# A change to a kernel

A Trainium2 kernel in raw Bass. Each change is traced through the code before it is run; then its result is given, and at the end why.

## The inputs

From the reference program:

~~~python
kernel_name = 'mk_xattn_ffn_d1_seqx_r4_39b0d5'
~~~

The reference program's inputs, by name, type and shape:

~~~text
x: float32 [2, 1024, 256]
ctx_1024: float32 [2, 64, 256]
fside_BxS2_0: float32 [2, 64]
L0_xattn_in_proj_weight: float32 [768, 256]
L0_xattn_in_proj_bias: float32 [768]
L0_xattn_out_proj_weight: float32 [256, 256]
L0_xattn_out_proj_bias: float32 [256]
L0_ffn_gate_w: float32 [8, 256]
L0_ffn_expert_bias: float32 [8]
L0_ffn_w1: float32 [8, 256, 704]
L0_ffn_w2: float32 [8, 704, 256]
L0_ffn_w3: float32 [8, 256, 704]
~~~

## The kernel

This version passes the check below. Parts that the changes do not touch are left out, as marked.

~~~python
from contextlib import ExitStack
import concourse.bass as bass
from concourse import mybir
ALU = mybir.AluOpType
ACT = mybir.ActivationFunctionType
F32 = mybir.dt.float32
F16 = mybir.dt.float16
I32 = mybir.dt.int32
AX = mybir.AxisListType
P = 128
LN_EPS = 1e-5
TINY = 1.2e-38
def xattn_moe(nc, x, ctx_in, abundance, w_in, b_in, w_out, b_out, gate_w, expert_bias, w1, w2, w3, out):
    B, N, D = x.shape
# ... lines 15 to 17 left out
    E, _, F = w1.shape
    KD = D // P
    KF = (F + P - 1) // P
    FL = F - (KF - 1) * P
    UT = N // P
    T = B * UT
    TOK = B * N
    SL = H * S2
    HS = SL // 2
    TOPK = 2
    J = (TOK * TOPK + E * (P - 1)) // P
    NOUT = HD + 1
    W13 = KD * F
    W2H = KF // 2 * D
    HALF = W13 + W2H
    WE = 2 * HALF
    FH = F // 2
    XR = D + E
    assert B == 2 and KD == 2 and E == 8 and UT == 8 and KF == 6 and FL == P // 2
    with ExitStack() as stack:
        def sb(name, shape, dt=F32):
            return stack.enter_context(nc.sbuf_tensor(name, shape, dt))
        def sem(name):
            return stack.enter_context(nc.semaphore(name))
        table = nc.dram_tensor("table", [TOK, XR], F32, kind="Internal").ap()
        acc = nc.dram_tensor("acc", [TOK + P, D], F32, kind="Internal").ap()
        table_v = table.rearrange("(b u p) d -> b u p d", b=B, p=P)
        acc_v = acc[0:TOK, :].rearrange("(b u p) d -> b u p d", b=B, p=P)
        w_hi = sb("w_hi", [P, E * WE], F16)
        w_lo = sb("w_lo", [P, E * WE], F16)
        ARENA = T * D + B * KD * SL
        arena = sb("arena", [P, ARENA])
        stage = [[sb(f"stage_w13_{i}", [P, W13]) for i in range(2)], [sb(f"stage_w2_{i}", [P, W2H]) for i in range(2)]]
        class Region:
            def __init__(self, base, start=0):
                self.base, self.at = base, start
            def __call__(self, cols, dt=F32):
                words = cols if dt != F16 else (cols + 1) // 2
                assert self.at + words <= self.base.shape[-1], (self.at, words)
                a = self.base[:, self.at:self.at + words]
                self.at += words
                return a if dt == F32 else a.bitcast(dt)
        take = Region(arena)
        xs = take(T * D).rearrange("p (t d) -> p t d", t=T)
        a_hi = [take(KD * SL, F16).rearrange("p (k n) -> p k n", k=KD) for _ in range(B)]
        a_lo = [take(KD * SL, F16).rearrange("p (k n) -> p k n", k=KD) for _ in range(B)]
        take = Region(w_hi[:, (E - 1) * WE:E * WE].bitcast(F32))
        prob = [take(SL) for _ in range(2)]
        take = Region(w_lo[:, (E - 1) * WE:E * WE].bitcast(F32))
        probT = [take(SL) for _ in range(2)]
        xn = [sb(f"xn{i}", [P, D]) for i in range(2)]
# ... lines 69 to 74 stand in the diff
        take = Region(arena, T * D)
        rank_w = take(T * E * E).rearrange("p (t e f) -> p t e f", t=T, e=E)
        pick = take(T * TOPK * E).rearrange("p (t k e) -> p t k e", t=T, k=TOPK)
        chosen = take(T * TOPK * E).rearrange("p (t k e) -> p t k e", t=T, k=TOPK)
        tile_cmp = take(J * E).rearrange("p (j e) -> p j e", j=J)
        r_small = [take(T * E).rearrange("p (t e) -> p t e", t=T) for _ in range(5)]
        tile_oh = take(J * E).rearrange("p (j e) -> p j e", j=J)
        ee_w = take(E * E).rearrange("p (e f) -> p e f", e=E)
        n_tiles, first_tile, last_tile = take(E), take(E), take(E)
        tile_exp, slot_tok, slot_pad = take(J), take(J), take(J)
        tile_off, idx_get, idx_put = (take(J).bitcast(I32) for _ in range(3))
        pos_k, pos_b, pos_a = (take(T * TOPK).rearrange("p (t k) -> p t k", k=TOPK) for _ in range(3))
        t_max, t_sum = take(T), take(T)
        pos_i = take(T * TOPK).bitcast(I32).rearrange("p (t k) -> p t k", k=TOPK)
        silu_warm = take(1)
        EARLY = T - 4
        take = Region(arena)
        LC = (KF - 1) * P
        hid = [take(KF * P) for _ in range(2)]
        sil = [take(F) for _ in range(2)]
        hT_hi = [take(KF * P, F16) for _ in range(2)]
        hT_lo = [take(LC, F16) for _ in range(2)]
        y_sb = [take(D) for _ in range(2)]
        gx = [take(XR) for _ in range(2)]
        gT_hi = [take(KD * P, F16) for _ in range(2)]
        gT_lo = [take(KD * P, F16) for _ in range(2)]
        assert take.at <= T * D + T * E * E + 2 * T * TOPK * E + J * E
        score_w = sb("score_w", [P, E])
        slot_score = [sb(f"slot_score{i}", [P, 1]) for i in range(2)]
        get_now = [sb(f"get_now{i}", [P, 1], I32) for i in range(2)]
        put_now = [sb(f"put_now{i}", [P, 1], I32) for i in range(2)]
        ident = sb("ident", [P, P])
        ones16 = sb("ones16", [P, P], F16)
        shares16 = sb("shares16", [P, P], F16)
        key_diag = sb("key_diag", [P, S2], F16)
        low_rows = sb("low_rows", [P, 1])
# ... lines 111 to 117 stand in the diff
        tile_edge = sb("tile_edge", [P, E, T])
        gateT = sb("gateT", [P, KD, E])
        woT = sb("woT", [P, KD, D])
        v_blk = sb("v_blk", [P, B, 8, 2 * NOUT])
        beta = sb("beta", [P, B, SL], F16)
        bo16 = sb("bo16", [P, D], F16)
        ebias = sb("ebias", [P, E])
        take = Region(w_hi[:, 3 * WE:(E - 1) * WE].bitcast(F32))
# ... lines 126 to 130 left out
        k_blk = [take(B * HS).rearrange("p (b n) -> p b n", b=B) for _ in range(2)]
# ... lines 132 to 139 left out
        take = Region(w_lo[:, 3 * WE:(E - 1) * WE].bitcast(F32))
# ... lines 141 to 146 left out
        bias16 = take(B * H, F16)
# ... lines 148 to 161 left out
        xT_hi = [sb(f"xThi{i}", [P, KD * P], F16) for i in range(2)]
        xT_lo = [sb(f"xTlo{i}", [P, KD * P], F16) for i in range(2)]
# ... lines 164 to 169 left out
        sel16 = sb("sel16", [P, T, E], F16)
# ... lines 171 to 178 left out
        names = """consts ctx_load wkv_load wq_load wo_load row_loads bo_load eb_load x_load0 x_load1 w_loads00 w_loads01 w_loads10 w_loads11 xn2_st0 xn2_st1 x2_st0 x2_st1 score_st zero_st
            cols_ps cols_sb ctxT_ps ctx_sb wkT_ps wkT_sb wvT_ps wvT_sb woT_ps woT_sb gT_ps gT_sb kT_ps kT_sb kblk0 kblk1
            v_ps v_sb a_ps a_hi_s a_lo_s ab_floor ab_mask_s ab_log_s bq_s bias_ps prep_dve bias_parts beta_s bo_s
            ln1_stats ln1_mv ln1_rstd ln1_rstd_b xn_ready xt_ps xt_hi xt_lo s_ps smax ssub p_exp pt_ps pt_sb
            o_ps o_recip o_norm ot_ps ot_sb attn_ps x2_ready ln2_stats ln2_mv ln2_rstd xn2_ready
            x2t_ps x2t_sb logit_ps logit_sb whi wlo
            route exp_in exp_out silu_table scores_in selected prefix_ps oneh_ready slots_ps get_ready put_ready experts_ready
# ... lines 186 to 192 left out
        def back(u, par, k):
            return u + (par - k) // 2, (par - k) % 2
        def attention_steps(eng, step):
            for t in range(6):
                step(t // 2, t % 2, t)
            with eng.Fori(3, UT - 1) as u:
                step(u, 0, None)
# ... lines 200 to 236 stand in the diff
            for j in range(3):
                step(j, j % 2)
            with eng.Fori(1, (J - 3) // 2) as v:
                step(2 * v + 1, 1)
                step(2 * v + 2, 0)
            for j in range(J - 2, J + 1):
                step(j, j % 2)
        def carry(eng):
            eng.sem_inc(s["carried_dve" if eng.engine == nc.vector.engine else "carried_pool"], 1)
        def rsqrt(eng, r, v, ve, w, w2, chain, base):
# ... lines 247 to 251 left out
            def scalar_op(*operands):
                if not isinstance(base, int):
# ... lines 254 to 256 left out
            scalar_op(r.bitcast(I32), ve.bitcast(I32), -0.5, float(0x5F3759DF), ALU.mult, ALU.add)
            go(eng.tensor_tensor(w, r, r, ALU.mult))
            go(eng.tensor_tensor(w, w, ve, ALU.mult))
            scalar_op(w2, w, 0.375, -1.25, ALU.mult, ALU.add)
            go(eng.tensor_tensor(w2, w2, w, ALU.mult))
            scalar_op(w2, w2, 1.875, None, ALU.add)
            go(eng.tensor_tensor(r, r, w2, ALU.mult))
            go(eng.tensor_tensor(w, r, r, ALU.mult))
            go(eng.tensor_tensor(w, w, ve, ALU.mult))
            scalar_op(w2, w, -0.5, 1.5, ALU.mult, ALU.add)
            go(eng.tensor_tensor(r, r, w2, ALU.mult))
            assert n[0] == RSQRT_OPS
# ... lines 269 to 272 left out
        assert J % 2 == 1
        block = stack.enter_context(nc.Block())
        @block.sync
        def _(sp):
            sp.dma_start(ctx_n, ctx_in.rearrange("b s d -> (b s) d")).then_inc(s["ctx_load"], 16)
            w_in_v = w_in.rearrange("(r p) d -> p r d", p=P)
            sp.dma_start(prep[:, 2:6, :], w_in_v[:, 2:6, :]).then_inc(s["wkv_load"], 16)
            sp.dma_start(prep[:, 0:2, :], w_in_v[:, 0:2, :]).then_inc(s["wq_load"], 16)
            sp.dma_start(wo_n, w_out.rearrange("(r p) d -> p r d", p=P)).then_inc(s["wo_load"], 16)
# ... lines 282 to 303 stand in the diff
                             src[c0:c0 + full * P, :].rearrange("(c p) d -> p c d", p=P)).then_inc(loaded, 16)
                c0 += full * P
                for r in range(2):
                    rows = c0 + r * FL if g == 0 else c0
                    sp.dma_start(dst[r * FL:(r + 1) * FL, full * D:W2H], src[rows:rows + FL, :]).then_inc(loaded, 16)
            for n in range(AHEAD):
                load(n)
            sp.wait_ge(s["consts"], N_CONST_EARLY)
            sp.dma_start(acc[TOK:TOK + P, :], zero_rows).then_inc(s["zero_st"], 16)
# ... lines 313 to 324 stand in the diff
                if here(t, 2):
                    bu, bt = u - 1, 2 * u + par - 2
                    if t is None:
                        acc_d = acc_v[par, bass.ds(bu, 1)].rearrange("u p d -> p (u d)")
                        x_s = xs[:, bass.ds(bt, 1), :].rearrange("p u d -> p (u d)")
                    else:
                        acc_d, x_s = acc_v[par, bu], xs[:, bt, :]
                    sp.wait_ge(s["x2_ready"], bt + 1)
                    sp.dma_start(acc_d, x_s).then_inc(x2_st[par], 16)
                if here(t, 3):
                    bu, bp = back(u, par, 3)
                    bt = 2 * bu + bp
                    if t is None:
                        tab_d = table_v[bp, bass.ds(bu, 1), :, 0:D].rearrange("u p d -> p (u d)")
                    else:
                        tab_d = table_v[bp, bu, :, 0:D]
# ... lines 341 to 347 stand in the diff
                sp.dma_start(table_v[b, :, :, D:XR].rearrange("u p e -> p u e"),
                             r_small[0][:, b:T:2, :]).then_inc(s["score_st"], 16)
            sp.wait_ge(s["put_done"], 16 * J)
            sp.dma_start(out.rearrange("b n d -> (b n) d"), acc[0:TOK, :]).then_inc(s["copied"], 16)
            sp.wait_ge(s["copied"], 16)
        @block.gpsimd
        def _(pool):
            n_c = [0]
            def const(ins):
                n_c[0] += 1
                ins.then_inc(s["consts"], 1)
                pool.wait_ge(s["consts"], n_c[0])
            const(pool.memset(ident[:, :], 0.0))
            const(pool.affine_select(out=ident[:, :], in_=ident[:, :], compare_op=ALU.not_equal, fill=1.0, base=0,
                                     pattern=[[-1, P]], channel_multiplier=1))
            const(pool.memset(ones_row[:, :], 1.0))
            const(pool.memset(ones16[:, :], 1.0))
            const(pool.memset(before_half[:, :], 0.5))
            const(pool.affine_select(out=before_half[:, :], in_=before_half[:, :], compare_op=ALU.is_gt, fill=0.0, base=0,
                                     pattern=[[1, P]], channel_multiplier=-1))
            const(pool.memset(head_mask[:, :], 1.0))
            const(pool.affine_select(out=head_mask[:, :], in_=head_mask[:, :], compare_op=ALU.is_ge, fill=0.0,
                                     base=0, pattern=[[-HD, 8]], channel_multiplier=1))
            const(pool.affine_select(out=head_mask[:, :], in_=head_mask[:, :], compare_op=ALU.is_ge, fill=0.0,
                                     base=HD - 1, pattern=[[HD, 8]], channel_multiplier=-1))
            const(pool.memset(key_diag[:, :], 0.0))
            for half in range(2):
                const(pool.affine_select(out=key_diag[:, :], in_=key_diag[:, :], compare_op=ALU.not_equal, fill=1.0,
                                         base=-half * S2, pattern=[[-1, S2]], channel_multiplier=1))
            const(pool.memset(low_rows[:, :], -1.0))
            const(pool.memset(low_rows[0:S2, :], 0.0))
            const(pool.memset(shares16[:, :], 2.0 / P))
            const(pool.memset(v_blk[:, :, :, :], 0.0))
            const(pool.memset(zero_rows[:, :], 0.0))
            assert n_c[0] == N_CONST_EARLY
            pool.wait_ge(s["kT_sb"], 2)
            for c in range(2):
                pool.tensor_tensor(k_blk[c][:, 1, :].rearrange("p (h s) -> p h s", h=8),
                                   kT[:, c, 1, 0:1, :].broadcast_to([P, 8, S2]),
# ... lines 387 to 393 stand in the diff
                const(pool.iota(tok_id[:, b:T:2], pattern=[[P, UT]], base=b * N + 1, channel_multiplier=1,
                                allow_small_or_imprecise_dtypes=True))
            const(pool.memset(lower[:, :, :], 1.0))
            const(pool.affine_select(out=lower[:, :, :], in_=lower[:, :, :], compare_op=ALU.is_gt, fill=0.0, base=0,
                                     pattern=[[1, E], [-1, E]], channel_multiplier=0))
            const(pool.memset(tie[:, :, :], -TINY))
            const(pool.affine_select(out=tie[:, :, :], in_=tie[:, :, :], compare_op=ALU.is_gt, fill=0.0, base=0,
                                     pattern=[[1, E], [-1, E]], channel_multiplier=0))
            const(pool.iota(tile_edge[:, :, :], pattern=[[0, E], [P, T]], base=0, channel_multiplier=0,
                            allow_small_or_imprecise_dtypes=True))
            assert n_c[0] == N_CONST
            pool.wait_ge(s["bias_parts"], 1)
            for b in range(B):
                pool.tensor_tensor(beta[:, b, :].rearrange("p (h s) -> p h s", h=H),
                                   bias16[:, b * H:(b + 1) * H, None].broadcast_to([P, H, S2]),
                                   key_diag[:, None, :].broadcast_to([P, H, S2]), ALU.mult).then_inc(s["beta_s"], 1)
            def weights_low(number, staged, cols):
# ... lines 411 to 417 stand in the diff
            def step(u, par, t):
                tt = 2 * u + par
                if t == 1:
                    pool.wait_ge(s["ln1_mv"], T)
                    rsqrt(pool, rs_all[:, FIRST:T], mv_all[:, FIRST:T, 1], rsw1[:, 0:REST],
                          rsw1[:, REST:2 * REST], rsw1[:, 2 * REST:3 * REST], "ln1_rstd_b", 0)
                if here(t, 3):
                    bt = tt - 3
# ... lines 426 to 438 stand in the diff
                pool.wait_ge(x2_st[b], 16 * UT)
                pool.wait_ge(xn2_st[b], 16 * UT)
            pool.wait_ge(s["score_st"], 16 * B)
            pool.wait_ge(s["get_ready"], 1)
            def gather(j, par, dyn):
                col = bass.ds(j, 1) if dyn else slice(j, j + 1)
                pool.tensor_copy(get_now[par][:, :], idx_get[:, col]).then_inc(s["get_idx"], 1)
                pool.wait_ge(s["get_idx"], j + 1)
                carry(pool)
                pool.indirect_dma_start(out=gx[par], out_offset=None, in_=table[:, :],
                                        in_offset=bass.IndirectOffsetOnAxis(ap=get_now[par][:, 0:1], axis=0))\
# ... lines 450 to 453 left out
            def step(j, par):
                static = isinstance(j, int)
                if not static or j + 2 < J:
# ... lines 457 to 459 left out
                if not static or j >= 1:
                    q = 1 - par
                    col = slice(j - 1, j) if static else bass.ds(j - 1, 1)
# ... lines 463 to 468 left out
                    pool.indirect_dma_start(out=acc[:, :],
                                            out_offset=bass.IndirectOffsetOnAxis(ap=put_now[q][:, 0:1], axis=0),
# ... lines 471 to 474 left out
        def _(act):
            act.dma_start(rows6[0:4, :], b_in[0:4 * P].rearrange("(r p) -> r p", p=P)).then_inc(s["row_loads"], 16)
            for r in range(2):
                act.dma_start(rows6[4:6, r * S2:(r + 1) * S2], abundance).then_inc(s["row_loads"], 16)
            act.dma_start(gate_n[:, :], gate_w).then_inc(s["row_loads"], 16)
            act.dma_start(bv_row[:, :], b_in[2 * D:3 * D].rearrange("(a n) -> a n", a=1)).then_inc(s["row_loads"], 16)
            act.dma_start(bo_all[:, :], b_out.rearrange("(a n) -> a n", a=1).broadcast_to([P, D]))\
# ... lines 482 to 494 stand in the diff
            act.activation(wkT, sc_ps[0][:, 0:KD * D].rearrange("p (k n) -> p k n", k=KD), ACT.Copy).then_inc(s["wkT_sb"], 1)
            act.wait_ge(s["wvT_ps"], 1)
            act.activation(wvT, sc_ps[0][:, 512:512 + KD * D].rearrange("p (k n) -> p k n", k=KD), ACT.Copy)\
                .then_inc(s["wvT_sb"], 1)
            act.wait_ge(s["woT_ps"], 1)
            act.activation(woT[:, :, :], pt_ps2[:, 0:2 * D].rearrange("p (k n) -> p k n", k=2), ACT.Copy)\
                .then_inc(s["woT_sb"], 1)
            for b in range(B):
                act.wait_ge(s["v_ps"], b + 1)
                act.wait_ge(s["ab_mask_s"], 1)
                for r in range(2):
                    rows = slice(r * S2, (r + 1) * S2)
# ... lines 507 to 509 left out
                    act.activation(v_blk[rows, b, :, r * NOUT + HD:(r + 1) * NOUT],
                                   ab_mask[rows, b:b + 1, None].broadcast_to([S2, 8, 1]), ACT.Copy).then_inc(s["v_sb"], 1)
            for n in range(8):
                b, c, k = n // 4, n // 2 % 2, n % 2
                act.wait_ge(s["a_ps"], n + 1)
                act.activation(a_hi[b][:, k, c * HS:(c + 1) * HS], a_bank(n), ACT.Copy).then_inc(s["a_hi_s"], 1)
            def tokens_high(tt, par, static):
# ... lines 517 to 519 left out
                act.activation(xT_hi[par][:, :], bk6[:, 0:KD * P], ACT.Copy).then_inc(s["xt_hi"], 1)
            for n in range(2):
                piece_high(n)
            tokens_high(0, 0, True)
            def step(u, par, t):
# ... lines 525 to 531 left out
                if t == 0:
                    for n in range(2, 4):
                        piece_high(n)
                if here(t, -1):
                    tokens_high(tt + 1, 1 - par, t is not None)
                if here(t, 4):
                    bt = tt - 4
                    act.wait_ge(s["x2t_ps"], bt + 1)
# ... lines 540 to 549 stand in the diff
                    if t is None or bt >= 1:
                        act.wait_ge(s["attn_ps"], bt)
                    act.activation(oT[:, :], bk6[:, KD * P:2 * KD * P], ACT.Copy).then_inc(s["ot_sb"], 1)
                if here(t, 1):
                    bt = tt - 1
                    for c in range(2):
# ... lines 556 to 568 stand in the diff
                act.wait_ge(s["gt_ps"], j + 1)
                if not isinstance(j, int) or j >= 2:
                    act.wait_ge(s["h_ps"], 2 * (j - 1))
                act.activation(gT_hi[par], bk6[:, 0:KD * P], ACT.Copy).then_inc(s["gt_hi"], 1)
            rows_high(0, 0)
            def step(j, par):
                static = isinstance(j, int)
                if not static or j < J:
# ... lines 577 to 581 left out
                    if not static or j + 1 < J:
# ... lines 583 to 586 left out
                    act.activation(hT_hi[par], hT_ps, ACT.Copy).then_inc(s["ht_hi"], 1)
            expert_steps(act, step)
        @block.vector
        def _(dve):
# ... lines 591 to 601 left out
            for c in range(2):
                dve.tensor_scalar(bq_blk[:, c, :], head_mask[:, :], bias_qk[:, c:c + 1], None, ALU.mult)\
                    .then_inc(s["bq_s"], 1)
            dve.wait_ge(s["ctxT_ps"], 1)
            for k in range(KD):
                dve.tensor_copy(ctxD[:, k],
                                bk6[:, k * P:(k + 1) * P].rearrange("p (b s) -> p b s", b=B)[:, :, None, :]
                                .broadcast_to([P, B, 2, S2])).then_inc(s["ctx_sb"], 1)
            dve.wait_ge(s["gT_ps"], 1)
            dve.tensor_copy(gateT[:, :, :], bk7[:, 0:KD * E].rearrange("p (k e) -> p k e", k=KD)).then_inc(s["gT_sb"], 1)
            for c in range(2):
                dve.wait_ge(s["kT_ps"], c + 1)
                dve.tensor_scalar(kT[:, c].rearrange("p b r s -> p (b r s)"), sc_ps[1][:, c * 512:c * 512 + B * P],
                                  bias_qk[:, 2 + c:3 + c], HD ** -0.5, ALU.add, ALU.mult).then_inc(s["kT_sb"], 1)
            dve.wait_ge(s["kT_sb"], 2)
            for c in range(2):
                dve.tensor_tensor(k_blk[c][:, 0, :].rearrange("p (h s) -> p h s", h=8),
                                  kT[:, c, 0, 0:1, :].broadcast_to([P, 8, S2]),
                                  head_mask[:, :, None].broadcast_to([P, 8, S2]), ALU.mult).then_inc(s["kblk0"], 1)
            dve.wait_ge(s["bias_ps"], 1)
            dve.wait_ge(s["ab_log_s"], 1)
            link(dve.tensor_tensor(bias_sum.rearrange("p (b n) -> p b n", b=B),
                                   bk6[:, 0:B * H].rearrange("p (b n) -> p b n", b=B),
                                   ab_log[:, :, None].broadcast_to([P, B, H]), ALU.add))
            link(dve.tensor_copy(bias16, bias_sum))
            link(dve.scalar_tensor_tensor(out=bias_rest, in0=bias16, scalar=low_rows[:, 0:1], in1=bias_sum,
                                          op0=ALU.mult, op1=ALU.add))
# ... lines 629 to 644 left out
            def tile(t, tt):
                return xs[:, tt, :] if t is not None else xs[:, bass.ds(tt, 1), :].rearrange("p u d -> p (u d)")
# ... lines 647 to 650 left out
            def ln1(t, tt, par):
                at = slice(tt, tt + 1) if t is not None else bass.ds(tt, 1)
                dve.tensor_scalar(xn[par][:, :], tile(t, tt), mv_all[:, at, 0], rs_all[:, at], ALU.subtract, ALU.mult)\
# ... lines 654 to 664 left out
            def rlink(ins):
                n_r[0] += 1
                ins.then_inc(s["route"], 1)
                dve.wait_ge(s["route"], n_r[0])
            score, ex, biased, rank_e, pos = r_small
            def gate_shift(a, b):
                dve.wait_ge(s["logit_sb"], b)
                rlink(dve.tensor_reduce(t_max[:, a:b], logits[:, a:b, :], AX.X, ALU.max))
                dve.tensor_tensor(ex[:, a:b, :], logits[:, a:b, :], t_max[:, a:b, None].broadcast_to([P, b - a, E]),
                                  ALU.subtract).then_inc(s["exp_in"], 1)
            def gate_scores(a, b, group):
                dve.wait_ge(s["exp_out"], group)
                rlink(dve.tensor_reduce(t_sum[:, a:b], ex[:, a:b, :], AX.X, ALU.add))
                rlink(dve.reciprocal(t_sum[:, a:b], t_sum[:, a:b]))
                dve.tensor_tensor(score[:, a:b, :], ex[:, a:b, :], t_sum[:, a:b, None].broadcast_to([P, b - a, E]),
                                  ALU.mult).then_inc(s["scores_in"], 1)
                dve.wait_ge(s["scores_in"], group)
                dve.wait_ge(s["eb_load"], 16)
                rlink(dve.tensor_tensor(biased[:, a:b, :], score[:, a:b, :], ebias[:, None, :].broadcast_to([P, b - a, E]),
                                        ALU.add))
            def beaten(a, b):
                shape = [P, b - a, E, E]
                rlink(dve.tensor_tensor(rank_w[:, a:b], biased[:, a:b, None, :].broadcast_to(shape),
                                        biased[:, a:b, :, None].broadcast_to(shape), ALU.subtract))
                rlink(dve.tensor_tensor(rank_w[:, a:b], rank_w[:, a:b], tie[:, None, :, :].broadcast_to(shape),
                                        ALU.is_gt))
            def ranks(a, b):
                rlink(dve.tensor_reduce(rank_e[:, a:b, :], rank_w[:, a:b], AX.X, ALU.add))
                dve.tensor_scalar(sel16[:, a:b, :], rank_e[:, a:b, :], float(TOPK), None, ALU.is_lt)\
                    .then_inc(s["selected"], 1)
            def step(u, par, t):
# ... lines 696 to 698 left out
                def maxima(c):
                    dve.wait_ge(s["s_ps"], 2 * tt + c + 1)
                    hh = slice(c * H // 2, (c + 1) * H // 2)
# ... lines 702 to 709 left out
                if here(t, 0):
                    if t is None or t >= 1:
# ... lines 712 to 726 left out
                if here(t, 2):
                    bt = tt - 2
                    dve.wait_ge(s["o_recip"], bt + 1)
                    if t is None or bt >= 1:
                        dve.wait_ge(s["ot_ps"], bt)
                    dve.tensor_tensor(o_sb[:, :].rearrange("p (h n) -> p h n", h=H), ov[:, :, 0:HD],
                                      o_inv[:, :, None].broadcast_to([P, H, HD]), ALU.mult).then_inc(s["o_norm"], 1)
                if here(t, -1):
                    tokens_low(tt + 1, 1 - par)
                if t == 1:
                    dve.wait_ge(s["bo_load"], 16)
                    link(dve.tensor_copy(bo16[:, :], bo_all))
                    link(dve.scalar_tensor_tensor(out=bo_rest, in0=bo16[:, :], scalar=low_rows[:, 0:1], in1=bo_all,
                                                  op0=ALU.mult, op1=ALU.add))
                    dve.tensor_copy(bo16[:, :], bo_rest).then_inc(s["bo_s"], 1)
                if here(t, 0):
                    maxima(1)
                    dve.wait_ge(s["smax"], 2 * (tt + 1))
                    if t is None or t >= 2:
                        dve.wait_ge(s["pt_ps"], 2 * (tt - 1))
                    dve.tensor_tensor(prob[par].rearrange("p (h n) -> p h n", h=H), sv,
                                      top[:, :, None].broadcast_to([P, H, S2]), ALU.subtract).then_inc(s["ssub"], 1)
                if here(t, 3):
# ... lines 750 to 752 left out
                    if t is None or bt >= 2:
                        dve.wait_ge(xn2_st[bp], 16 * bu)
                        dve.wait_ge(s["x2t_ps"], bt - 1)
                    dve.tensor_scalar(xn2[bp][:, :], tile(t, bt), mv2[:, 0:1], rs2[:, 0:1], ALU.subtract, ALU.mult)\
# ... lines 757 to 759 left out
                if here(t, 4):
                    bt = tt - 4
                    dve.wait_ge(s["logit_ps"], bt + 1)
                    lo = logits[:, bt, :] if t is not None else logits[:, bass.ds(bt, 1), :].rearrange("p u e -> p (u e)")
# ... lines 764 to 766 left out
                if here(t, 2):
# ... lines 768 to 772 left out
                    if t is None or bt >= 1:
# ... lines 774 to 783 left out
            for k in range(TOPK):
                rlink(dve.tensor_scalar(chosen[:, :, k, :], rank_e, float(k), None, ALU.is_equal))
            dve.wait_ge(s["prefix_ps"], 1)
            rlink(dve.tensor_tensor(count_w[:, :, :], bk7[:, 0:E, None].broadcast_to([P, E, T]), tile_edge[:, :, :],
                                    ALU.is_gt))
            rlink(dve.tensor_reduce(n_tiles[:, :], count_w[:, :, :], AX.X, ALU.add))
            rlink(dve.tensor_tensor(ee_w[:, :, :], lower[:, :, :], n_tiles[:, None, :].broadcast_to([P, E, E]), ALU.mult))
            rlink(dve.tensor_reduce(first_tile[:, :], ee_w[:, :, :], AX.X, ALU.add))
            rlink(dve.tensor_tensor(last_tile[:, :], first_tile[:, :], n_tiles[:, :], ALU.add))
            rlink(dve.tensor_scalar(first_tile[:, :], first_tile[:, :], float(P), None, ALU.mult))
            rlink(dve.tensor_tensor(pos, bk6[:, 0:T * E].rearrange("p (t e) -> p t e", t=T),
                                    first_tile[:, None, :].broadcast_to([P, T, E]), ALU.add))
            rlink(dve.tensor_tensor(pick, chosen, pos[:, :, None, :].broadcast_to([P, T, TOPK, E]), ALU.mult))
            rlink(dve.tensor_reduce(pos_k[:, :, :], pick, AX.X, ALU.add))
            rlink(dve.tensor_copy(pos_i[:, :, :], pos_k[:, :, :]))
            rlink(dve.tensor_scalar(pos_i[:, :, :], pos_i[:, :, :], 7, None, ALU.logical_shift_right))
# ... lines 800 to 811 stand in the diff
            dve.wait_ge(s["slots_ps"], 1)
            rlink(dve.tensor_copy(slot_tok[:, :], bk7[:, 64:64 + J]))
            dve.tensor_scalar(idx_get[:, :], slot_tok[:, :], -1.0, 0.0, ALU.add, ALU.max).then_inc(s["get_ready"], 1)
            rlink(dve.tensor_scalar(slot_pad[:, :], slot_tok[:, :], 0.0, pad_row[:, 0:1], ALU.is_equal, ALU.mult))
            dve.scalar_tensor_tensor(out=idx_put[:, :], in0=slot_tok[:, :], scalar=-1.0, in1=slot_pad[:, :],
                                     op0=ALU.add, op1=ALU.add).then_inc(s["put_ready"], 1)
            rlink(dve.tensor_scalar(tile_exp[:, :], tile_exp[:, :], float(E - 1), None, ALU.min))
            rlink(dve.tensor_tensor(tile_oh[:, :, :], iota_p[:, None, 0:E].broadcast_to([P, J, E]),
                                    tile_exp[:, :, None].broadcast_to([P, J, E]), ALU.is_equal))
# ... lines 821 to 823 left out
            def slots(j, par):
                static = isinstance(j, int)
                dve.wait_ge(gathered[par], 16 * ((j - par) // 2 + 1) if static else 8 * (j - par) + 16)
                oh = tile_oh[:, j, :] if static else tile_oh[:, bass.ds(j, 1), :].rearrange("p u e -> p (u e)")
                if not static or j >= 1:
                    dve.wait_ge(s["sc_ready"], j)
                dve.tensor_tensor(score_w[:, :], gx[par][:, D:XR], oh, ALU.mult).then_inc(s["sc_tmp"], 1)
# ... lines 831 to 835 left out
            def step(j, par):
                static = isinstance(j, int)
                if not static or j < J:
                    for a, b, at in ((0, FH, 0), (FH, F, FH), (LC, F, F)):
                        c = a // FH
                        dve.wait_ge(s["silu_done"], 2 * j + c + 1)
                        dve.scalar_tensor_tensor(out=hid[par][:, at:at + b - a], in0=h3_ps[:, c, a - c * FH:b - c * FH],
                                                 scalar=slot_score[par][:, 0:1], in1=sil[par][:, a:b],
                                                 op0=ALU.mult, op1=ALU.mult).then_inc(s["h_ready"], 1)
                    if not static or j + 1 < J:
# ... lines 846 to 852 left out
                if not static or j < J:
# ... lines 854 to 859 left out
        def _(pe):
# ... lines 861 to 915 left out
            def x_transpose(tt, par):
                pe.wait_ge(s["xn_ready"], tt + 1)
                if not isinstance(tt, int) or tt >= 1:
# ... lines 919 to 922 left out
            def scores_half(par, c):
                o = sc_ps[par][:, c * HS:(c + 1) * HS]
                cols = slice(c * HS, (c + 1) * HS)
                first = True
                for k in range(KD):
                    kk = slice(k * P, (k + 1) * P)
                    for l, r in ((xT_hi, a_hi), (xT_hi, a_lo), (xT_lo, a_hi)):
                        pe.matmul(o, l[par][:, kk], r[par][:, k, cols], start=first, stop=False)
                        first = False
                return pe.matmul(o, ones16[:, :], beta[:, par, cols], start=False, stop=True)
            pe.wait_ge(s["bias_parts"], 1)
            x_transpose(0, 0)
            def step(u, par, t):
                tt = 2 * u + par
                if here(t, 0):
                    pe.wait_ge(s["xt_lo"], tt + 1)
                    if t is None or t >= 2:
                        pe.wait_ge(s["ssub"], tt - 1)
                    elif t == 0:
                        pe.wait_ge(s["a_lo_s"], 8)
                        pe.wait_ge(s["beta_s"], 1)
                    elif t == 1:
                        pe.wait_ge(s["beta_s"], 2)
                    scores_half(par, 0).then_inc(s["s_ps"], 1)
                if here(t, 2):
                    bt = tt - 2
                    pe.wait_ge(s["pt_sb"], 2 * (bt + 1))
                    if t is None or bt >= 1:
# ... lines 951 to 953 left out
                    if t is None or t >= 5:
# ... lines 955 to 959 left out
                if here(t, -1):
                    if t is None or t >= 3:
                        pe.wait_ge(s["x2_ready"], tt - 2)
                    x_transpose(tt + 1, 1 - par)
                if here(t, 4):
                    bt = tt - 4
                    pe.wait_ge(s["xn2_ready"], bt + 1)
                    if t is None or bt >= 1:
# ... lines 968 to 973 left out
                if here(t, 2):
                    bt = tt - 2
                    pe.wait_ge(s["o_norm"], bt + 1)
                    if t is None or bt >= 1:
# ... lines 978 to 983 left out
                if here(t, 1):
                    bt = tt - 1
                    pe.wait_ge(s["p_exp"], bt + 1)
                    for c in range(2):
                        if t is None or bt >= 1:
                            pe.wait_ge(s["pt_sb"], 2 * bt)
                        if c == 0 and (t is None or bt >= 3):
# ... lines 991 to 994 left out
                        ins.then_inc(s["pt_ps"], 1)
# ... lines 996 to 1004 left out
                if here(t, 4):
                    bt = tt - 4
                    pe.wait_ge(s["x2t_sb"], bt + 1)
                    if t is None or bt >= 1:
# ... lines 1009 to 1019 left out
            earlier_partitions(True)
            for t in range(T - 1):
                pe.matmul(bk6[:, (t + 1) * E:T * E].rearrange("p (t e) -> p t e", e=E), ones16[:, :],
                          sel16[:, t:t + 1, :].broadcast_to([P, T - 1 - t, E]), start=False, stop=False,
                          skip_group_check=True)
            earlier_partitions(False)
            for t in range(T):
# ... lines 1027 to 1038 stand in the diff
                    pe.wait_ge(s["gt_lo"], j)
                for k in range(KD):
                    ins = pe.transpose(bk6[:, k * P:(k + 1) * P], gx[par][:, k * P:(k + 1) * P], idt)
                ins.then_inc(s["gt_ps"], 1)
            x_rows(0, 0, 16)
            def step(j, par):
                static = isinstance(j, int)
                q = 1 - par
                if not static or j < J:
                    col = slice(j, j + 1) if static else bass.ds(j, 1)
# ... lines 1049 to 1052 left out
                    for c in range(2):
                        for ps, half in ((h1_ps, 0), (h3_ps, 1)):
                            for k in range(KD):
                                kk = slice(k * P, (k + 1) * P)
                                cols = bass.ds(e * WE + (half * HALF + k * F + c * FH), FH)
                                pe.matmul(ps[:, c, :], gT_hi[par][:, kk], w_hi[:, cols], start=k == 0, stop=False)
                                pe.matmul(ps[:, c, :], gT_lo[par][:, kk], w_hi[:, cols], start=False, stop=False)
                                ins = pe.matmul(ps[:, c, :], gT_hi[par][:, kk], w_lo[:, cols], start=False,
                                                stop=k == KD - 1)
                        ins.then_inc(s["h_ps"], 1)
                if not static or j + 1 < J:
                    x_rows(j + 1, q, 16 * ((j + 1 - q) // 2 + 1) if static else 8 * (j + 1 - q) + 16)
                if not static or j >= 1:
                    colp = slice(j - 1, j) if static else bass.ds(j - 1, 1)
# ... lines 1067 to 1070 left out
                    for c in range(KF):
                        off = W13 + c * D if c < KF // 2 else HALF + W13 + (c - KF // 2) * D
                        cc = slice(c * P, (c + 1) * P)
                        cols = bass.ds(ep * WE + off, D)
                        pe.matmul(bk7[:, 0:D], hT_hi[q][:, cc], w_hi[:, cols], start=c == 0, stop=False)
                        if c < KF - 1:
                            pe.matmul(bk7[:, 0:D], hT_lo[q][:, cc], w_hi[:, cols], start=False, stop=False)
                        rows = P if c < KF - 1 else FL
                        ins = pe.matmul(bk7[:, 0:D], hT_hi[q][0:rows, cc], w_lo[0:rows, cols], start=False,
                                        stop=c == KF - 1)
                    ins.then_inc(s["y_ps"], 1)
                if not static or j < J:
                    pe.wait_ge(s["h_ready"], 3 * (j + 1))
                    if not static or j >= 1:
                        pe.wait_ge(s["ht_lo"], 2 * j)
                    for c in range(KF):
# ... lines 1087 to 1093 stand in the diff
_INS = ["x", "ctx_1024", "fside_BxS2_0", "L0_xattn_in_proj_weight", "L0_xattn_in_proj_bias",
        "L0_xattn_out_proj_weight", "L0_xattn_out_proj_bias", "L0_ffn_gate_w", "L0_ffn_expert_bias",
        "L0_ffn_w1", "L0_ffn_w2", "L0_ffn_w3"]
def kernel(**inputs):
    import numpy as _np
    import concourse.bacc as _bacc
    from concourse import mybir as _mybir
# ... lines 1101 to 1103 left out
    for name in _INS:
        a = _np.ascontiguousarray(inputs[name])
        arrays[f"in_{name}"] = a
        args.append(nc.dram_tensor(f"in_{name}", a.shape, _mybir.dt.from_np(a.dtype), kind="ExternalInput").ap())
    shape = inputs["x"].shape
    args.append(nc.dram_tensor("out_0", shape, _mybir.dt.float32, kind="ExternalOutput").ap())
# ... lines 1110 to 1112 left out
~~~

## The check

Each version is built for the chip and then run in the instruction-level simulator with its race detector on. The run must end, and the outputs must be finite and agree with the reference within bounds. A version can fail by a data race, a semaphore race, a deadlock, NaN or inf, wrong values, a read of memory that it has not written, or a refusal by the build. The simulator fills memory that was never written with NaN and refuses most reads of bytes that still belong to an earlier tile. The race detector takes semaphore waits and drains, with what follows from them, as order. Queue order serves between TensorE's matmuls and transposes, except in the row-tile case below; on another engine it does not order a compute instruction's write after an earlier compute instruction's read, whatever the distance. It also counts as data races, when nothing orders them, two engines on one PSUM bank and 32-partition quadrant, reads included; two matmuls from different row tiles of one tiling mode into one bank and quadrant; and two Pool instructions in which different Q7 cores both read or both write the same 16 partitions, the cores being counted from each operand's start partition. A wait on an engine's compute instruction covers its earlier compute instructions. Most reads of SBUF or PSUM bytes last written under another tensor's name are refused, padding included.

## Change 1, to the kernel above

~~~diff
--- before.py
+++ after.py
@@ -69,6 +69,7 @@
         xn2 = [sb(f"xn2{i}", [P, D]) for i in range(2)]
         take = Region(arena)
         oneh_b = take(T * TOPK * P, F16).rearrange("p (n s) -> p n s", s=P)
+        oneh_a = take(T * TOPK * J).rearrange("p (n j) -> p n j", j=J)
         val_a = take(T * TOPK * (J + 1), F16).rearrange("p (n j) -> p n j", j=J + 1)
         count_w = take(E * T).rearrange("p (e t) -> p e t", e=E)
         assert take.at <= T * D
@@ -111,7 +112,6 @@
         before_half = sb("before_half", [P, P], F16)
         iota_p = sb("iota_p", [P, P])
         tok_id = sb("tok_id", [P, T])
-        iota16 = sb("iota16", [P, P], F16)
         pad_row = sb("pad_row", [P, 1])
         tie = sb("tie", [P, E, E])
         lower = sb("lower", [P, E, E])
@@ -200,37 +200,32 @@
                 step(u, 1, None)
             for t in range(T - 2, T + 4):
                 step(t // 2, t % 2, t)
-        HALVES = [(0, 0), (0, 1), (1, 0), (1, 1), (2, 1), (3, 1)] + [(e, 0) for e in range(2, 7)] \
-            + [(e, 1) for e in range(4, 7)] + [(7, 0), (7, 1)]
-        assert sorted(HALVES) == [(e, g) for e in range(E) for g in range(2)]
-        PIECES = 2 * len(HALVES)
-        AHEAD = 4
         STEPS = T + 4
-        EXTRA = 2
-        extra = (AHEAD + EXTRA, AHEAD + EXTRA + 1)
-        LATE = AHEAD + 2 + STEPS
-        def staging(n):
-            if AHEAD <= n < LATE:
-                return n % 2, int(n in extra)
-            return n % 2, n // 2 % 2
-        def step_piece(t):
-            return AHEAD + t + 2 * (not isinstance(t, int) or t >= EXTRA)
+        STEP_HALVES = [(1, 0), (1, 1), (2, 1)] + [(e, 0) for e in range(2, 7)] + [(3, 1), (4, 1)]
+        BESIDE = {4: (5, 1), 14: (6, 1)}
+        PIECES = [(0, g, kind, g) for g in range(2) for kind in range(2)]
+        AHEAD = len(PIECES)
+        at_step = []
+        for t in range(STEPS):
+            at_step.append([len(PIECES)])
+            PIECES.append((*STEP_HALVES[t // 2], t % 2, 0))
+            if t - t % 2 in BESIDE:
+                at_step[t].append(len(PIECES))
+                PIECES.append((*BESIDE[t - t % 2], t % 2, 1))
+        LATE = len(PIECES)
+        PIECES += [(E - 1, g, kind, 1 - g) for g in range(2) for kind in range(2)]
+        assert len({p[:3] for p in PIECES}) == len(PIECES) == 4 * E
+        def loop_piece(u, par):
+            return 2 * u + par + (at_step[6][0] - 6)
         def rank(n):
-            same = [m for m in range(n) if staging(m) == staging(n)]
+            same = [m for m in range(n) if PIECES[m][2:] == PIECES[n][2:]]
             return len(same), same[-1] if same else None
-        def piece_columns(n, u=None):
-            kind = n % 2
-            width = (W13, W2H)[kind]
-            if u is not None:
-                return bass.ds((u - 1) * WE + kind * W13, width)
-            e, g = HALVES[n // 2]
+        def piece_columns(n):
+            e, g, kind, _ = PIECES[n]
             at = e * WE + g * HALF + kind * W13
-            return slice(at, at + width)
-        def piece_at(u, par, t):
-            if t is None:
-                return stage[par][0], piece_columns(par, u), rank(AHEAD)[0] + u
-            n = step_piece(t)
-            return stage[par][0], piece_columns(n), rank(n)[0]
+            return slice(at, at + (W13, W2H)[kind])
+        def loop_columns(u, par):
+            return bass.ds((u - 1) * WE + par * W13, (W13, W2H)[par])
         def here(t, lag):
             return t is None or 0 <= t - lag < T
         def expert_steps(eng, step):
@@ -282,22 +277,23 @@
             sp.wait_ge(s["wkv_load"], 16)
             for b in range(B):
                 sp.dma_start(xs[:, b:T:2, :], x[b].rearrange("(u p) d -> p u d", p=P)).then_inc(s[f"x_load{b}"], 16)
-            def load(n, number=None, u=None):
-                kind, buf = staging(n) if u is None else (n, 0)
-                if u is not None:
-                    sp.wait_ge(s["whi"], number - 1)
-                    sp.wait_ge(s["wlo"], number - 1)
-                elif rank(n)[0]:
-                    sp.wait_ge(s["whi"], rank(n)[1] + 1)
-                    sp.wait_ge(s["wlo"], rank(n)[1] + 1)
-                e, g = HALVES[n // 2] if u is None else (bass.ds(u - 1, 1), 0)
+            def load(n, kind=None, expert=None):
+                if kind is None:
+                    e, g, kind, buf = PIECES[n]
+                    if rank(n)[0]:
+                        sp.wait_ge(s["whi"], rank(n)[1] + 1)
+                        sp.wait_ge(s["wlo"], rank(n)[1] + 1)
+                else:
+                    e, g, buf = bass.ds(expert, 1), 0, 0
+                    sp.wait_ge(s["whi"], n - 1)
+                    sp.wait_ge(s["wlo"], n - 1)
                 dst, loaded = stage[kind][buf], w_loads[kind][buf]
                 if kind == 0:
                     src = (w1, w3)[g][e]
-                    src = src.rearrange("(k p) f -> p k f", p=P) if u is None else src.rearrange("e (k p) f -> p (e k) f", p=P)
+                    src = src.rearrange("(k p) f -> p k f", p=P) if expert is None else src.rearrange("e (k p) f -> p (e k) f", p=P)
                     sp.dma_start(dst.rearrange("p (k f) -> p k f", k=KD), src).then_inc(loaded, 16)
                     return
-                src = w2[e] if u is None else w2[e].rearrange("e f d -> (e f) d")
+                src = w2[e] if expert is None else w2[e].rearrange("e f d -> (e f) d")
                 c0 = g * KF // 2 * P
                 full = KF // 2 - 1
                 sp.dma_start(dst[:, 0:full * D].rearrange("p (c d) -> p c d", c=full),
@@ -313,12 +309,10 @@
             load(AHEAD)
             def step(u, par, t):
                 if t is None:
-                    load(1 - par, step_piece(2 * u + par) + 1, u + par)
+                    load(loop_piece(u, par) + 1, 1 - par, u + par - 1)
                 elif t + 1 < STEPS:
-                    if t + 1 == EXTRA:
-                        for n in extra:
-                            load(n)
-                    load(step_piece(t + 1))
+                    for n in at_step[t + 1]:
+                        load(n)
                 if t == T:
                     for n in (LATE, LATE + 1):
                         load(n)
@@ -341,7 +335,7 @@
                     sp.wait_ge(s["xn2_ready"], bt + 1)
                     sp.dma_start(tab_d, xn2[bp][:, :]).then_inc(xn2_st[bp], 16)
             attention_steps(sp, step)
-            for n in range(LATE + 2, PIECES):
+            for n in range(LATE + 2, len(PIECES)):
                 load(n)
             sp.wait_ge(s["scores_in"], 2)
             for b in range(B):
@@ -387,7 +381,6 @@
                                    head_mask[:, :, None].broadcast_to([P, 8, S2]), ALU.mult).then_inc(s["kblk1"], 1)
             const(pool.iota(iota_p[:, :], pattern=[[1, P]], base=0, channel_multiplier=0,
                             allow_small_or_imprecise_dtypes=True))
-            const(pool.tensor_copy(iota16[:, :], iota_p[:, :]))
             const(pool.iota(pad_row[:, :], pattern=[[0, 1]], base=TOK + 1, channel_multiplier=1,
                             allow_small_or_imprecise_dtypes=True))
             for b in range(B):
@@ -411,7 +404,7 @@
                 pool.wait_ge(s["whi"], number + 1)
                 pool.tensor_tensor(w_lo[:, cols], staged[:, :], w_hi[:, cols], ALU.subtract).then_inc(s["wlo"], 1)
             def piece_low(n):
-                kind, buf = staging(n)
+                kind, buf = PIECES[n][2:]
                 weights_low(n, stage[kind][buf], piece_columns(n))
             for n in range(AHEAD):
                 piece_low(n)
@@ -426,13 +419,14 @@
                     pool.wait_ge(s["ln2_mv"], bt + 1)
                     rsqrt(pool, rs2[:, :], mv2[:, 1:2], rsw2[:, 0:1], rsw2[:, 1:2], rsw2[:, 2:3], "ln2_rstd",
                           bt * RSQRT_OPS)
-                if t == EXTRA:
-                    for n in extra:
+                if t is None:
+                    weights_low(loop_piece(u, par), stage[par][0], loop_columns(u, par))
+                else:
+                    for n in at_step[t]:
                         piece_low(n)
-                weights_low(step_piece(tt), *piece_at(u, par, t)[0:2])
             attention_steps(pool, step)
             pool.wait_ge(s["o_ps"], T)
-            for n in range(LATE, PIECES):
+            for n in range(LATE, len(PIECES)):
                 piece_low(n)
             pool.wait_ge(s["zero_st"], 16)
             for b in range(2):
@@ -482,13 +476,12 @@
                 .then_inc(s["bo_load"], 16)
             act.dma_start(ebias[:, :], expert_bias.rearrange("(a n) -> a n", a=1).broadcast_to([P, E]))\
                 .then_inc(s["eb_load"], 16)
-            def weights_high(staged, cols, count, kind, buf):
+            def weights_high(cols, count, kind, buf):
                 loads = 16 if kind == 0 else 48
                 act.wait_ge(w_loads[kind][buf], loads * (count + 1))
-                act.activation(w_hi[:, cols], staged[:, :], ACT.Copy).then_inc(s["whi"], 1)
+                act.activation(w_hi[:, cols], stage[kind][buf][:, :], ACT.Copy).then_inc(s["whi"], 1)
             def piece_high(n):
-                kind, buf = staging(n)
-                weights_high(stage[kind][buf], piece_columns(n), rank(n)[0], kind, buf)
+                weights_high(piece_columns(n), rank(n)[0], *PIECES[n][2:])
             act.wait_ge(s["ab_floor"], 1)
             act.activation(ab_log[:, :], ab_log[:, :], ACT.Ln).then_inc(s["ab_log_s"], 1)
             act.wait_ge(s["wkT_ps"], 1)
@@ -540,10 +533,10 @@
                     if t is None or bt >= 1:
                         act.wait_ge(s["logit_ps"], bt)
                     act.activation(xn2T[:, :], pt_ps2[:, 0:KD * P], ACT.Copy).then_inc(s["x2t_sb"], 1)
-                if t == EXTRA:
-                    for n in extra:
-                        piece_high(n)
-                weights_high(*piece_at(u, par, t), par, 0)
+                if t is None:
+                    weights_high(loop_columns(u, par), rank(at_step[6][0])[0] + u - 3, par, 0)
+                else:
+                    piece_high(at_step[t][0])
                 if here(t, 2):
                     bt = tt - 2
                     act.wait_ge(s["ot_ps"], bt + 1)
@@ -556,13 +549,16 @@
                         act.wait_ge(s["pt_ps"], 2 * bt + c + 1)
                         act.activation(probT[1 - par][:, c * HS:(c + 1) * HS], pt_ps2[:, c * HS:(c + 1) * HS], ACT.Copy)\
                             .then_inc(s["pt_sb"], 1)
+                if t is not None:
+                    for n in at_step[t][1:]:
+                        piece_high(n)
             attention_steps(act, step)
-            piece_high(LATE)
-            piece_high(LATE + 1)
+            act.wait_ge(s["pt_ps"], 2 * T)
+            for n in (LATE, LATE + 1):
+                piece_high(n)
             act.wait_ge(s["exp_in"], 2)
             act.activation(r_small[1][:, EARLY:T, :], r_small[1][:, EARLY:T, :], ACT.Exp).then_inc(s["exp_out"], 1)
-            act.wait_ge(s["pt_ps"], 2 * T)
-            for n in range(LATE + 2, PIECES):
+            for n in range(LATE + 2, len(PIECES)):
                 piece_high(n)
             act.activation(silu_warm, ident[:, 0:1], ACT.Silu).then_inc(s["silu_table"], 1)
             def rows_high(j, par):
@@ -800,12 +796,21 @@
             rlink(dve.tensor_copy(pos_a[:, :, :], pos_i[:, :, :]))
             rlink(dve.scalar_tensor_tensor(out=pos_b[:, :, :], in0=pos_a[:, :, :], scalar=-float(P), in1=pos_k[:, :, :],
                                            op0=ALU.mult, op1=ALU.add))
-            for n in range(T * TOPK):
-                tt, k = n // TOPK, n % TOPK
-                dve.tensor_scalar(oneh_b[:, n, :], iota16[:, :], pos_b[:, tt, k:k + 1], None, ALU.is_equal)\
-                    .then_inc(s["oneh_ready"], 1)
-                dve.tensor_scalar(val_a[:, n, 0:J], iota16[:, 0:J], pos_a[:, tt, k:k + 1], tok_id[:, tt:tt + 1],
-                                  ALU.is_equal, ALU.mult).then_inc(s["oneh_ready"], 1)
+            NP = T * TOPK
+            pa = pos_a[:, :, :].rearrange("p t k -> p (t k)")
+            pb = pos_b[:, :, :].rearrange("p t k -> p (t k)")
+            def one_hot_b(i):
+                nn = slice(i * NP // 2, (i + 1) * NP // 2)
+                dve.tensor_tensor(oneh_b[:, nn, :], iota_p[:, None, :].broadcast_to([P, NP // 2, P]),
+                                  pb[:, nn, None].broadcast_to([P, NP // 2, P]), ALU.is_equal).then_inc(s["oneh_ready"], 1)
+            rlink(dve.tensor_tensor(oneh_a, iota_p[:, None, 0:J].broadcast_to([P, NP, J]),
+                                    pa[:, :, None].broadcast_to([P, NP, J]), ALU.is_equal))
+            dve.tensor_tensor(val_a[:, :, 0:J].rearrange("p (t k) j -> p t k j", k=TOPK),
+                              oneh_a.rearrange("p (t k) j -> p t k j", k=TOPK),
+                              tok_id[:, :, None, None].broadcast_to([P, T, TOPK, J]), ALU.mult)\
+                .then_inc(s["oneh_ready"], 1)
+            one_hot_b(0)
+            one_hot_b(1)
             rlink(dve.tensor_tensor(tile_cmp[:, :, :], iota_p[:, 0:J, None].broadcast_to([P, J, E]),
                                     last_tile[:, None, :].broadcast_to([P, J, E]), ALU.is_ge))
             rlink(dve.tensor_reduce(tile_exp[:, :], tile_cmp[:, :, :], AX.X, ALU.add))
@@ -1027,12 +1032,13 @@
                 ins = pe.matmul(bk7[:, 0:E], ones16[:, :], sel16[:, t, :], start=t == 0, stop=t == T - 1)
             ins.then_inc(s["prefix_ps"], 1)
             for n in range(T * TOPK):
-                pe.wait_ge(s["oneh_ready"], 2 * (n + 1))
+                if n % T == 0:
+                    pe.wait_ge(s["oneh_ready"], 2 + n // T)
                 ins = pe.matmul(bk7[:, 64:64 + J], oneh_b[:, n, :], val_a[:, n, 0:J], start=n == 0,
                                 stop=n == T * TOPK - 1)
             ins.then_inc(s["slots_ps"], 1)
             pe.wait_ge(s["experts_ready"], 1)
-            pe.wait_ge(s["wlo"], PIECES)
+            pe.wait_ge(s["wlo"], len(PIECES))
             def x_rows(j, par, j1):
                 pe.wait_ge(gathered[par], j1)
                 if not isinstance(j, int) or j >= 1:
@@ -1087,7 +1093,7 @@
                         ins = pe.transpose(hT_ps[:, c * P:(c + 1) * P], hid[par][:, c * P:(c + 1) * P], idt)
                     ins.then_inc(s["ht_ps"], 1)
             expert_steps(pe, step)
-N_CONST = 27
+N_CONST = 26
 N_CONST_EARLY = 17
 RSQRT_OPS = 12
 ROW_DMAS = 5
~~~

### Trace

1. Hunks in order.
- Regions: `oneh_a` is added in the arena between `oneh_b` and `val_a`; `iota16` is removed.
- Piece plan: `HALVES`, `staging`, `step_piece`, `extra` become the list `PIECES` of (expert, g, kind, buf), with `at_step`, `BESIDE`, `loop_piece`, `loop_columns`. Touches `stage`, `w_loads`, `whi`, `wlo`, `w_hi`, `w_lo`.
- SP `load` and its attention `step`: which pieces are loaded at which step.
- Pool: the `iota16` const is gone; `piece_low` and the step call use the new plan.
- ACT: `weights_high`, `piece_high`, the step calls, and the `pt_ps` wait moved ahead of piece LATE.
- DVE: 32 pairs of one-hot instructions become four wide ones; `oneh_ready` counts 3.
- PE: the `oneh_ready` thresholds, and `wlo` against `len(PIECES)`.
- `N_CONST` 27 to 26.

2. Sizes. UT = 8, B = 2, so T = 16 and STEPS = 20. KD = 2 gives D = 256. TOK = 2048, so J = (4096 + 1016)//128 = 39. Arena words: `oneh_b` 4096 fp16 = 2048, `oneh_a` 32*39 = 1248, `val_a` 32*40 fp16 = 640, `count_w` 128. The sum is 4064, and `assert take.at <= T * D` allows 4096. The build does not stop there.

3. Piece list by hand. Pieces 0..3 are expert 0, with buf = g. `STEP_HALVES` has ten halves: (1,0), (1,1), (2,1), (2,0), (3,0), (4,0), (5,0), (6,0), (3,1), (4,1).
- at_step: 0:[4], 1:[5], 2:[6], 3:[7], 4:[8,9], 5:[10,11], 6:[12], …, 13:[19], 14:[20,21], 15:[22,23], 16:[24], 17:[25], 18:[26], 19:[27].
- LATE = 28, and pieces 28..31 are expert 7. There are 32 entries, all distinct, and `== 4 * E` holds.
- Piece 9 is (5,1,0,1), 11 is (5,1,1,1), 21 is (6,1,0,1), 23 is (6,1,1,1).

4. Does the dynamic loop agree with the list? `attention_steps` runs t = 0..5 unrolled, then `eng.Fori(3, UT - 1)` for u = 3..6 (tt = 6..13), then t = 14..19. `loop_piece(3,0)` = 6 + (12 - 6) = 12, and `loop_piece(6,1)` = 19, matching at_step. `loop_columns` uses expert u - 1 = 2..5, matching (2,0)..(5,0). The ACT count at u = 3 is `rank(at_step[6][0])[0]`: kind 0 buf 0 was used by 0, 4, 6, 8, so it is 4; kind 1 buf 0 by 1, 5, 7, 10, also 4. The indices agree.

5. SP runs one step ahead. Which call loads each piece?
- `load(AHEAD)` loads 4. Static t = 0..5 load `at_step[t + 1]`: 5, 6, 7, then 8 and 9, then 10 and 11, then 12.
- Loop trips run `load(loop_piece(u, par) + 1, 1 - par, u + par - 1)`, one load each. (3,0): 13, kind 1, expert 2. (3,1): 14, kind 0, expert 3. Last, (6,1): 20, kind 0, expert 6.
- The wait in these is `whi` and `wlo` at n - 1; the previous user of the same buffer is n - 2, which needs n - 1. That is sufficient (for 13 the previous user is 10, needing 11, and 12 is waited for).
- Static t = 14 loads `at_step[15]` = [22, 23]. t = 15 loads 24, and so on.

6. Is piece 21 loaded anywhere? It belongs to `at_step[14]`, and that list would be loaded by the step with t + 1 = 14, which is the loop trip u = 6, par = 1. That trip takes the `if t is None` branch and issues exactly one load, piece 20. The t = 14 trip goes to `at_step[15]`. The branch `if t == T` loads 28 and 29, and the tail loads 30 and 31. No printed line loads 21, and the SP hunk shows the whole loading part of `step`. The first `BESIDE` entry, at 4, does not meet this because t = 3 is static.

7. Who needs it? ACT at t = 14 does `piece_high(at_step[t][0])`, piece 20, and then at the end of the step `for n in at_step[t][1:]`, piece 21. `weights_high` does `act.wait_ge(w_loads[kind][buf], loads * (count + 1))`. For kind 0 buf 1 the earlier pieces are 2 and 9, so rank is 2 and the threshold 16 * 3 = 48. The increments so far are 16 (piece 2) + 16 (piece 9) = 32. ACT stays there with `whi` = 21.

8. Can a later load on the same semaphore release it? The next kind 0 buf 1 load is piece 28, at SP t = 16. Its `rank(28)[1]` is 21, so it waits `whi >= 22`, which only ACT past piece 21 can give. Even before that, SP at t = 16 runs `load(25)`: kind 1 buf 0, previous user 22, needing `whi >= 23`. SP stops there. Pool stops too, since `piece_low(21)` waits `whi >= 22`. ACT waits on SP and SP on ACT: a cycle on every schedule.

9. Does something fail earlier? Consts: one `const(...)` is removed, so 26 fits `N_CONST`. The new DVE operands have at most three free dims, all in SBUF, and `oneh_a` is written under an `rlink` before `val_a` reads it; PE waits 2 for n < 16 and 3 after. These run after attention, so they are not reached. Pieces 9 and 11 write expert 5's second half of `w_hi` and `w_lo` at steps 4 and 5, a region shared with setup temporaries whose layout is in left-out lines. The only late temporary printed is `bo_all`, read by DVE at t = 1; where it lies is not shown, so no race can be established.

10. Moved `pt_ps` wait: ACT now waits `2 * T` before writing expert 7's columns of `w_hi`, where `prob` lies. That is the stricter placement, and it is not reached in any case.

11. Weighing. The certain fault is the missing load of piece 21 at the boundary from the loop to the unrolled tail; nothing printed fails before it with certainty. The forecast is that the build goes through and the run stops around step 14 to 16, with ACT on `w_loads01` at 48, SP and Pool on `whi`, and the remaining engines behind them.

Verdict before the run: it deadlocks (chance of passing: 3 in 100).

### Result

The version deadlocked.

~~~text
DeadlockException: Deadlock detected!
simulate(): machine quiescent with 19 timeline(s) still parked — deadlock:
  core 0 I-1173: parked on SemWait { wait: SyncWait { sync_type: semaphore, id: 111, ant_name: Some("w_loads01"), wait_mode: sem_ge_imm, wait_value: Some(48), wait_reg: None }, receive_overhead_ns: 8 }
  core 0 I-1812: parked on SemWait { wait: SyncWait { sync_type: semaphore, id: 173, ant_name: Some("ln2_rstd"), wait_mode: sem_ge_imm, wait_value: Some(156), wait_reg: None }, receive_overhead_ns: 11 }
  core 0 I-227: parked on SemWait { wait: SyncWait { sync_type: semaphore, id: 170, ant_name: Some("x2_ready"), wait_mode: sem_ge_imm, wait_value: Some(14), wait_reg: None }, receive_overhead_ns: 0 }
  core 0 I-2735: parked on SemWait { wait: SyncWait { sync_type: semaphore, id: 161, ant_name: Some("p_exp"), wait_mode: sem_ge_imm, wait_value: Some(15), wait_reg: None }, receive_overhead_ns: 12 }
  core 0 I-646: parked on SemWait { wait: SyncWait { sync_type: semaphore, id: 179, ant_name: Some("whi"), wait_mode: sem_ge_imm, wait_value: Some(22), wait_reg: None }, receive_overhead_ns: 35 }
[cut]
~~~

## Trying a fix

Step 6 found it: ACT's `w_loads01` wait for 48 is piece 21's, and Pool's `whi` wait for 22 follows it. `x2_ready` 14 parks SP at t = 15, before step 8's stop. The repair loads piece 21 at t = 14, the first unrolled tail step. The message is cut.

~~~diff
--- before.py
+++ after.py
@@ -312,5 +312,6 @@
                     load(loop_piece(u, par) + 1, 1 - par, u + par - 1)
                 elif t + 1 < STEPS:
-                    for n in at_step[t + 1]:
+                    missed = at_step[t][1:] if t == T - 2 else []
+                    for n in missed + at_step[t + 1]:
                         load(n)
                 if t == T:
~~~

Piece 21's buffer was last used by piece 9, so its load needs only `whi` and `wlo` at 10; its 16 makes 48, and piece 28 still waits for 22. Pieces are loaded once each. The remaining risk lies after attention: `oneh_a` pushes `val_a` and `count_w` up to arena word 4064, over the last `xs` tiles, and whether DVE waits there for the `x2_st` stores likely rests on left-out lines. Chance of passing: 72 in 100.

The patched version passed the check.

The pass confirms that piece 21's missing load was the cause, and that this load lets the run end; the patched version was not run on a chip. The patch cures the fault and keeps the piece plan. It gives up the step of lead for piece 21, which SP now loads at t = 14, the step that uses it. The doubt about `x2_st` guessed at left-out lines; the check met no fault there.

## Why change 1 failed

The rule comes from the code and the message: a wait needs enough increments on its semaphore, and one that no reachable instruction can complete never ends. The old plan's only extra pieces were loaded at `t + 1 == EXTRA`, a static step, which protected it. A chip would hang too: the Trainium skill's hang page lists unsatisfiable semaphore waits as a cause (not run).

The trace in hindsight. The forecast of a deadlock was right, and step 6 decided it by finding piece 21 without a load; step 7 holds too.

Step 8 is false in "SP at t = 16 runs `load(25)`" and "SP stops there". At t = 15 `load(24)` needs only `whi` and `wlo` at 21, which are met; SP then parks on `x2_ready` (bt = 13) and does not reach t = 16. SP's wait therefore leads back to ACT through DVE, which waits on `ln2_rstd`, and through Pool, whose `rsqrt` for that tile comes after its `whi` wait. Step 11 repeats it in "SP and Pool on `whi`": of the two, only Pool is on `whi`.

Step 9 is false in "The only late temporary printed is `bo_all`": DVE also writes and reads `bo_rest` at t = 1, and where it lies is not shown either. The step left the expert 5 region open because of left-out lines; the patched version keeps those writes and passed, which settles that doubt for the check.

To carry over. When a load runs one step ahead of its use across a dynamic loop and unrolled ends, list which trip issues each piece, above all for the first step after the loop when that step takes more pieces than a loop trip issues.
